# Edge projection of the GINE layers: the bond rows are made once in layer 0, kept in DRAM, and reloaded by every layer

A Trainium2 kernel in raw Bass, reviewed for correctness before it was run.

## The reference

~~~python
import numpy as np
import jax
import jax.numpy as jnp
def _softmax(x, axis=-1):
    return jax.nn.softmax(x, axis=axis)
def _gelu(x):
    return jax.nn.gelu(x, approximate=True)
def _silu(x):
    return jax.nn.silu(x)
def _sigmoid(x):
    return jax.nn.sigmoid(x)
def _layernorm(x, axis=-1, eps=1e-05):
    m = jnp.mean(x, axis=axis, keepdims=True)
    v = jnp.var(x, axis=axis, keepdims=True)
    return (x - m) / jnp.sqrt(v + eps)
def _scatter_add(tgt, idx, src, axis=0):
    return tgt.at[idx].add(src)
def _segment_sum(src, seg, n):
    return jax.ops.segment_sum(src, seg, n)
kernel_name = 'mk_gnn_preln_d4_gnn_r8_354eee'
def setup_inputs(seed: int=0):
    np.random.seed(seed)
    _w = jnp.asarray
    def _rec_inputs():
        import jax
        import jax.numpy as jnp
        _gk = jax.random.key(seed)
        x = -0.000202 + 1 * jax.random.normal(jax.random.fold_in(_gk, 1), (12500, 128), jnp.float32)
        src = jax.random.randint(jax.random.fold_in(_gk, 2), (200000,), 0, 12500, jnp.int32)
        dst = jax.random.randint(jax.random.fold_in(_gk, 3), (200000,), 0, 12500, jnp.int32)
        _o = jnp.argsort(dst, stable=True)
        src = src[_o]
        dst = dst[_o]
        edge_attr_128 = 5.93493e-05 + 1.00006 * jax.random.normal(jax.random.fold_in(_gk, 11), (200000, 128), jnp.float32)
        return (x, src, dst, edge_attr_128)
    x, src, dst, edge_attr_128 = _rec_inputs()
    def _L0_gnn_setup():
        import jax, jax.numpy as jnp
        import numpy as np
        BN_EPS = 1e-05
        def _bn(x, g, b):
            mu = jnp.mean(x, axis=0)
            var = jnp.mean(jnp.square(x - mu), axis=0)
            return g * (x - mu) * jax.lax.rsqrt(var + BN_EPS) + b
        key = jax.random.key(seed)
        ks = jax.random.split(key, 18)
        N, E, Cin, H, L, Cout = (6250, 75000, 128, 128, 3, 128)
        s_in = 1.0 / np.sqrt(Cin)
        s_h = 1.0 / np.sqrt(H)
        s_2h = 1.0 / np.sqrt(2 * H)
        return {'x': jax.random.normal(ks[0], (N, Cin), jnp.float32), 'edge_index': jax.random.randint(ks[1], (2, E), 0, N, jnp.int32), 'edge_attr': jax.random.normal(ks[2], (E, Cin), jnp.float32), 'W_atom': jax.random.normal(ks[3], (Cin, H), jnp.float32) * s_in, 'b_atom': jnp.zeros((H,), jnp.float32), 'W_bond': jax.random.normal(ks[4], (Cin, H), jnp.float32) * s_in, 'b_bond': jnp.zeros((H,), jnp.float32), 'eps': jnp.zeros((L,), jnp.float32), 'W1': jax.random.normal(ks[5], (L, H, 2 * H), jnp.float32) * s_h, 'b1': jnp.zeros((L, 2 * H), jnp.float32), 'g1': jnp.ones((L, 2 * H), jnp.float32), 'be1': jnp.zeros((L, 2 * H), jnp.float32), 'W2': jax.random.normal(ks[6], (L, 2 * H, H), jnp.float32) * s_2h, 'b2': jnp.zeros((L, H), jnp.float32), 'gn': jnp.ones((L, H), jnp.float32), 'bet': jnp.zeros((L, H), jnp.float32), 'W_out': jax.random.normal(ks[7], (H, Cout), jnp.float32) * s_h, 'b_out': jnp.zeros((Cout,), jnp.float32)}
    _L0_gnn_all = _L0_gnn_setup()
    _L0_gnn_in = {k: v for k, v in _L0_gnn_all.items() if k in ('W_atom', 'b_atom', 'W_bond', 'b_bond', 'eps', 'W1', 'b1', 'g1', 'be1', 'W2', 'b2', 'gn', 'bet', 'W_out', 'b_out')}
    del _L0_gnn_all
    def _L1_gnn_setup():
        import jax, jax.numpy as jnp
        import numpy as np
        N_NODES = 12500
        N_EDGES = 78125
        D_IN = 128
        D_OUT = 128
        key = jax.random.key(seed)
        k1, k2, k3, k4, k5 = jax.random.split(key, 5)
        scale = 1.0 / np.sqrt(D_IN)
        x = jax.random.normal(k1, (N_NODES, D_IN), dtype=jnp.float32)
        edge_index = jax.random.randint(k2, (2, N_EDGES), 0, N_NODES, dtype=jnp.int64)
        W_l = jax.random.normal(k3, (D_IN, D_OUT), dtype=jnp.float32) * scale
        b_l = jax.random.normal(k4, (D_OUT,), dtype=jnp.float32) * scale
        W_r = jax.random.normal(k5, (D_IN, D_OUT), dtype=jnp.float32) * scale
        return {'x': x, 'edge_index': edge_index, 'W_l': W_l, 'b_l': b_l, 'W_r': W_r}
    _L1_gnn_all = _L1_gnn_setup()
    _L1_gnn_in = {k: v for k, v in _L1_gnn_all.items() if k in ('W_l', 'b_l', 'W_r')}
    del _L1_gnn_all
    def _L2_gnn_setup():
        import jax, jax.numpy as jnp
        import numpy as np
        N = 12500
        E = 200000
        IN_DIM = 128
        HEADS = 4
        OUT_DIM = 32
        ALPHA = 0.2
        EPS = 1e-08
        key = jax.random.key(seed)
        k1, k2, k3, k4, k5, k6 = jax.random.split(key, 6)
        x = jax.random.normal(k1, (N, IN_DIM), dtype=jnp.float32)
        edge_index = jax.random.randint(k2, (2, E), 0, N, dtype=jnp.int64)
        W = jax.random.normal(k3, (IN_DIM, HEADS * OUT_DIM), dtype=jnp.float32) * (2.0 / IN_DIM) ** 0.5
        A_left = jax.random.normal(k4, (HEADS, OUT_DIM, 1), dtype=jnp.float32) * (2.0 / OUT_DIM) ** 0.5
        A_right = jax.random.normal(k5, (HEADS, OUT_DIM, 1), dtype=jnp.float32) * (2.0 / OUT_DIM) ** 0.5
        residual_projection = jax.random.normal(k6, (IN_DIM, HEADS * OUT_DIM), dtype=jnp.float32) * (2.0 / IN_DIM) ** 0.5
        return {'x': x, 'edge_index': edge_index, 'W': W, 'A_left': A_left, 'A_right': A_right, 'residual_projection': residual_projection}
    _L2_gnn_all = _L2_gnn_setup()
    _L2_gnn_in = {k: v for k, v in _L2_gnn_all.items() if k in ('W', 'A_left', 'A_right', 'residual_projection')}
    del _L2_gnn_all
    def _L3_gnn_setup():
        import jax, jax.numpy as jnp
        import numpy as np
        N_NODES = 6250
        C_IN = 128
        C_OUT = 128
        N_EDGES = 100000
        NEG_SLOPE_GAT = 0.2
        NEG_SLOPE_ACT = 0.01
        EPS = 1e-05
        def _gatv2_block(x, edge_index, W_l, W_r, att, bias, ln_w, ln_b):
            n = x.shape[0]
            loop = jnp.arange(n, dtype=edge_index.dtype)
            src = jnp.concatenate([edge_index[0], loop])
            dst = jnp.concatenate([edge_index[1], loop])
            x_l = x @ W_l
            x_r = x @ W_r
            m = x_l[src] + x_r[dst]
            logits = jax.nn.leaky_relu(m, NEG_SLOPE_GAT) @ att
            seg_max = jax.ops.segment_max(logits, dst, num_segments=n)
            expv = jnp.exp(logits - seg_max[dst])
            denom = jax.ops.segment_sum(expv, dst, num_segments=n)
            alpha = expv / denom[dst]
            out = jax.ops.segment_sum(alpha[:, None] * x_l[src], dst, num_segments=n) + bias
            out = jax.nn.leaky_relu(out, NEG_SLOPE_ACT)
            mu = out.mean()
            out = out - mu
            std = jnp.sqrt((out * out).mean())
            out = out / (std + EPS)
            return out * ln_w + ln_b
        key = jax.random.key(seed)
        ks = jax.random.split(key, 8)
        s_in = 1.0 / np.sqrt(C_IN)
        x = jax.random.normal(ks[0], (N_NODES, C_IN), dtype=jnp.float32)
        edge_index = jax.random.randint(ks[1], (2, N_EDGES), 0, N_NODES, dtype=jnp.int64)
        W_l = jax.random.uniform(ks[2], (C_IN, C_OUT), jnp.float32, -s_in, s_in)
        W_r = jax.random.uniform(ks[3], (C_IN, C_OUT), jnp.float32, -s_in, s_in)
        att = jax.random.uniform(ks[4], (C_OUT,), jnp.float32, -1.0 / np.sqrt(C_OUT), 1.0 / np.sqrt(C_OUT))
        bias = jnp.zeros((C_OUT,), jnp.float32)
        ln_w = jnp.ones((C_OUT,), jnp.float32)
        ln_b = jnp.zeros((C_OUT,), jnp.float32)
        return {'x': x, 'edge_index': edge_index, 'W_l': W_l, 'W_r': W_r, 'att': att, 'bias': bias, 'ln_w': ln_w, 'ln_b': ln_b}
    _L3_gnn_all = _L3_gnn_setup()
    _L3_gnn_in = {k: v for k, v in _L3_gnn_all.items() if k in ('W_l', 'W_r', 'att', 'bias', 'ln_w', 'ln_b')}
    del _L3_gnn_all
    return {'x': x, 'src': src, 'dst': dst, 'edge_attr_128': edge_attr_128, 'L0_gnn_W_atom': _L0_gnn_in['W_atom'], 'L0_gnn_b_atom': _L0_gnn_in['b_atom'], 'L0_gnn_W_bond': _L0_gnn_in['W_bond'], 'L0_gnn_b_bond': _L0_gnn_in['b_bond'], 'L0_gnn_eps': _L0_gnn_in['eps'], 'L0_gnn_W1': _L0_gnn_in['W1'], 'L0_gnn_b1': _L0_gnn_in['b1'], 'L0_gnn_g1': _L0_gnn_in['g1'], 'L0_gnn_be1': _L0_gnn_in['be1'], 'L0_gnn_W2': _L0_gnn_in['W2'], 'L0_gnn_b2': _L0_gnn_in['b2'], 'L0_gnn_gn': _L0_gnn_in['gn'], 'L0_gnn_bet': _L0_gnn_in['bet'], 'L0_gnn_W_out': _L0_gnn_in['W_out'], 'L0_gnn_b_out': _L0_gnn_in['b_out'], 'L1_gnn_W_l': _L1_gnn_in['W_l'], 'L1_gnn_b_l': _L1_gnn_in['b_l'], 'L1_gnn_W_r': _L1_gnn_in['W_r'], 'L2_gnn_W': _L2_gnn_in['W'], 'L2_gnn_A_left': _L2_gnn_in['A_left'], 'L2_gnn_A_right': _L2_gnn_in['A_right'], 'L2_gnn_residual_projection': _L2_gnn_in['residual_projection'], 'L3_gnn_W_l': _L3_gnn_in['W_l'], 'L3_gnn_W_r': _L3_gnn_in['W_r'], 'L3_gnn_att': _L3_gnn_in['att'], 'L3_gnn_bias': _L3_gnn_in['bias'], 'L3_gnn_ln_w': _L3_gnn_in['ln_w'], 'L3_gnn_ln_b': _L3_gnn_in['ln_b']}
def reference(x, src, dst, edge_attr_128, L0_gnn_W_atom, L0_gnn_b_atom, L0_gnn_W_bond, L0_gnn_b_bond, L0_gnn_eps, L0_gnn_W1, L0_gnn_b1, L0_gnn_g1, L0_gnn_be1, L0_gnn_W2, L0_gnn_b2, L0_gnn_gn, L0_gnn_bet, L0_gnn_W_out, L0_gnn_b_out, L1_gnn_W_l, L1_gnn_b_l, L1_gnn_W_r, L2_gnn_W, L2_gnn_A_left, L2_gnn_A_right, L2_gnn_residual_projection, L3_gnn_W_l, L3_gnn_W_r, L3_gnn_att, L3_gnn_bias, L3_gnn_ln_w, L3_gnn_ln_b):
    import jax
    import jax.numpy as jnp
    def _L0_gnn_ref(x, edge_index, edge_attr, W_atom, b_atom, W_bond, b_bond, eps, W1, b1, g1, be1, W2, b2, gn, bet, W_out, b_out):
        import jax, jax.numpy as jnp
        import numpy as np
        BN_EPS = 1e-05
        def _bn(x, g, b):
            mu = jnp.mean(x, axis=0)
            var = jnp.mean(jnp.square(x - mu), axis=0)
            return g * (x - mu) * jax.lax.rsqrt(var + BN_EPS) + b
        N = x.shape[0]
        L = eps.shape[0]
        src, dst = (edge_index[0], edge_index[1])
        h = x @ W_atom + b_atom
        ea = edge_attr @ W_bond + b_bond
        for i in range(L):
            msg = jax.nn.relu(h[src] + ea)
            agg = jax.ops.segment_sum(msg, dst, num_segments=N)
            z = (1.0 + eps[i]) * h + agg
            z = z @ W1[i] + b1[i]
            z = jax.nn.relu(_bn(z, g1[i], be1[i]))
            z = z @ W2[i] + b2[i]
            h = jax.nn.relu(_bn(z, gn[i], bet[i]))
        return h @ W_out + b_out
    def _L1_gnn_ref(x, edge_index, W_l, b_l, W_r):
        import jax, jax.numpy as jnp
        import numpy as np
        N_NODES = 12500
        N_EDGES = 78125
        D_IN = 128
        D_OUT = 128
        src = edge_index[0]
        dst = edge_index[1]
        n = x.shape[0]
        msgs = x[src]
        agg = jax.ops.segment_sum(msgs, dst, num_segments=n)
        deg = jax.ops.segment_sum(jnp.ones_like(dst, dtype=x.dtype), dst, num_segments=n)
        mean = agg / jnp.maximum(deg, 1.0)[:, None]
        return mean @ W_l + b_l + x @ W_r
    def _L2_gnn_ref(x, edge_index, W, A_left, A_right, residual_projection):
        import jax, jax.numpy as jnp
        import numpy as np
        N = 12500
        E = 200000
        IN_DIM = 128
        HEADS = 4
        OUT_DIM = 32
        ALPHA = 0.2
        EPS = 1e-08
        n = x.shape[0]
        H = jnp.matmul(x, W).reshape(n, HEADS, OUT_DIM).transpose(1, 0, 2)
        H_s = jnp.einsum('hnd,hd->hn', H, A_left[..., 0])
        H_t = jnp.einsum('hnd,hd->hn', H, A_right[..., 0])
        src = edge_index[0]
        tgt = edge_index[1]
        s = H_s[:, src] + H_t[:, tgt]
        s = jnp.where(s >= 0, s, ALPHA * s)
        s = jnp.exp(s - jnp.max(s))
        denom = jnp.zeros((HEADS, n), dtype=s.dtype).at[:, src].add(s)
        alpha = s / (denom[:, src] + EPS)
        H_sf = H[:, tgt]
        agg = jnp.zeros((HEADS, n, OUT_DIM), dtype=H.dtype).at[:, src].add(alpha[..., None] * H_sf)
        agg = agg + jnp.matmul(x, residual_projection).reshape(n, HEADS, OUT_DIM).transpose(1, 0, 2)
        res = agg.transpose(1, 0, 2).reshape(n, HEADS * OUT_DIM)
        return jax.nn.elu(res)
    def _L3_gnn_ref(x, edge_index, W_l, W_r, att, bias, ln_w, ln_b):
        import jax, jax.numpy as jnp
        import numpy as np
        N_NODES = 6250
        C_IN = 128
        C_OUT = 128
        N_EDGES = 100000
        NEG_SLOPE_GAT = 0.2
        NEG_SLOPE_ACT = 0.01
        EPS = 1e-05
        def _gatv2_block(x, edge_index, W_l, W_r, att, bias, ln_w, ln_b):
            n = x.shape[0]
            loop = jnp.arange(n, dtype=edge_index.dtype)
            src = jnp.concatenate([edge_index[0], loop])
            dst = jnp.concatenate([edge_index[1], loop])
            x_l = x @ W_l
            x_r = x @ W_r
            m = x_l[src] + x_r[dst]
            logits = jax.nn.leaky_relu(m, NEG_SLOPE_GAT) @ att
            seg_max = jax.ops.segment_max(logits, dst, num_segments=n)
            expv = jnp.exp(logits - seg_max[dst])
            denom = jax.ops.segment_sum(expv, dst, num_segments=n)
            alpha = expv / denom[dst]
            out = jax.ops.segment_sum(alpha[:, None] * x_l[src], dst, num_segments=n) + bias
            out = jax.nn.leaky_relu(out, NEG_SLOPE_ACT)
            mu = out.mean()
            out = out - mu
            std = jnp.sqrt((out * out).mean())
            out = out / (std + EPS)
            return out * ln_w + ln_b
        return _gatv2_block(x, edge_index, W_l, W_r, att, bias, ln_w, ln_b)
    edge_index = jnp.stack([src, dst])
    h = jnp.maximum(_layernorm(x, axis=-1), 0.0)
    x = x + _L0_gnn_ref(h, edge_index, edge_attr_128, L0_gnn_W_atom, L0_gnn_b_atom, L0_gnn_W_bond, L0_gnn_b_bond, L0_gnn_eps, L0_gnn_W1, L0_gnn_b1, L0_gnn_g1, L0_gnn_be1, L0_gnn_W2, L0_gnn_b2, L0_gnn_gn, L0_gnn_bet, L0_gnn_W_out, L0_gnn_b_out)
    h = jnp.maximum(_layernorm(x, axis=-1), 0.0)
    x = x + _L1_gnn_ref(h, edge_index, L1_gnn_W_l, L1_gnn_b_l, L1_gnn_W_r)
    h = jnp.maximum(_layernorm(x, axis=-1), 0.0)
    x = x + _L2_gnn_ref(h, edge_index, L2_gnn_W, L2_gnn_A_left, L2_gnn_A_right, L2_gnn_residual_projection)
    h = jnp.maximum(_layernorm(x, axis=-1), 0.0)
    x = x + _L3_gnn_ref(h, edge_index, L3_gnn_W_l, L3_gnn_W_r, L3_gnn_att, L3_gnn_bias, L3_gnn_ln_w, L3_gnn_ln_b)
    return x
_drawn_inputs = setup_inputs
def setup_inputs(seed=0):
    import zlib
    import numpy as np
    out = dict(_drawn_inputs(seed))
    spreads = {'L0_gnn_b_atom': (0.0, 0.293),
     'L0_gnn_b_bond': (0.0, 0.1),
     'L0_gnn_eps': (0.0, 0.8),
     'L0_gnn_b1': (0.0, 0.8),
     'L0_gnn_g1': (1.0, 0.2),
     'L0_gnn_be1': (0.0, 0.1),
     'L0_gnn_b2': (0.0, 0.8),
     'L0_gnn_gn': (1.0, 0.2),
     'L0_gnn_bet': (0.0, 0.1),
     'L0_gnn_b_out': (0.0, 0.1),
     'L3_gnn_bias': (0.0, 0.1),
     'L3_gnn_ln_w': (1.0, 0.2),
     'L3_gnn_ln_b': (0.0, 0.1)}
    factors = {'L3_gnn_W_r': 8.0, 'L3_gnn_att': 3.244}
    for name, (base, spread) in spreads.items():
        noise = np.random.default_rng([zlib.crc32(name.encode()), seed]).standard_normal(out[name].shape)
        drawn = base * np.exp(spread * noise) if base else spread * noise
        out[name] = jnp.asarray(drawn.astype(out[name].dtype))
    for name, factor in factors.items():
        out[name] = (out[name] * factor).astype(out[name].dtype)
    return out
~~~

## The kernel before

This version passed the check below.

Parts that the change does not touch are left out, as marked.

~~~python
from contextlib import ExitStack, contextmanager
import itertools
import concourse.bass as bass
from concourse import mybir
P = 128
N, E, D = 12500, 200000, 128
BLOCKS = -(-N // P)
NP = BLOCKS * P
TILES = -(-E // P)
UNROLL = 16
G = 4
GROUP = G * P
GROUPS = -(-E // GROUP)
GSTEPS = GROUPS + BLOCKS - 1
KG = -(-GSTEPS // P)
CTL = KG * P
RING = 16
LAG = 4
SORT_ROUNDS = -(-TILES // UNROLL)
TPAD = SORT_ROUNDS * UNROLL
EG = TPAD // G
KT = -(-TPAD // P)
COLS = KT * P
PAD_SRC = NP
PAD_DST = 20000
LAST_ROWS = N - (BLOCKS - 1) * P
W = 132
NB = 7
NR = BLOCKS // NB
L = 3
HID = 256
HEADS = 4
HD = 32
BN_EPS = 1e-5
LN_EPS = 1e-5
REC = TPAD * P
KEY_BITS = 14
KEY_TOP = 1 << 16
KEY_PAD = (1 << KEY_BITS) - 1
SPAN = 2048
LISTS = REC // SPAN
ALU = mybir.AluOpType
ACT = mybir.ActivationFunctionType
F32 = mybir.dt.float32
I32 = mybir.dt.int32
PART = (TPAD + 1) // 2
AX = mybir.AxisListType.X
ds = bass.ds
class Kept:
    pass
class Soft:
    def __init__(self, sem):
        self.sem, self.base = sem, 0
SOFT = []
@contextmanager
def phase(nc, name, sems, soft=()):
    with ExitStack() as ctx:
        names = sems.split() + ["gate"]
        first = SOFT[-1].sem.num + 1
        handles = [nc.alloc_semaphore(f"{name}_{n}", num=first + i) for i, n in enumerate(names)]
        s = {**dict(zip(names, handles)), **dict(zip(dict(soft), SOFT))}
        def sb(n, shape, dt=F32):
            return ctx.enter_context(nc.sbuf_tensor(f"{name}_{n}", shape, dt))
        def ps(n, shape, dt=F32):
            return ctx.enter_context(nc.psum_tensor(f"{name}_{n}", shape, dt))
# ... lines 66 to 70 left out
        for h in handles:
            nc.release_semaphore(h)
def await_(eng, s, sem, value):
# ... lines 74 to 76 left out
    eng.sem_inc(s["gate"], 1)
def wait_soft(eng, soft, value):
    eng.wait_ge(soft.sem, soft.base + value)
def along(ap, n):
    return ap.unsqueeze(2).to_broadcast([ap.shape[0], ap.shape[1], n])
def across(ap, k):
    return ap.unsqueeze(1).to_broadcast([ap.shape[0], k, ap.shape[1]])
def constants(nc, k):
# ... lines 85 to 103 left out
def histogram(nc, k, name, rows_dram, cols_dram, start):
    with phase(nc, name, "firsts v tile fetched sums done", soft={"line": 16}) as (block, s, sb, ps):
# ... lines 106 to 116 left out
        def _(pool):
            pool.wait_ge(s["tile"], 1)
            pool.indirect_dma_start(line[:, :], None, rows_dram, bass.IndirectOffsetOnAxis(
                ap=tile_i[:, 0:1], axis=0)).then_inc(s["line"].sem, 16)
            wait_soft(pool, s["line"], 16)
            pool.sem_inc(s["fetched"], 1)
# ... lines 123 to 149 left out
def group_tables(nc, k, name, start, from_sort):
    with phase(nc, name, "iota v src grp tabled row_in done cnt sums cut split turned out",
# ... lines 152 to 173 left out
        def _(pool):
            nc.gpsimd.iota(line_i[:, :], pattern=[[1, GROUPS]], base=0, channel_multiplier=0).then_inc(s["iota"], 1)
            pool.wait_ge(s["grp"], 1)
            for i in range(KG):
                if i >= 2:
                    pool.wait_ge(s["split"], i - 1)
                pool.indirect_dma_start(raw[:, i % 2, :], None, table, bass.IndirectOffsetOnAxis(
                    ap=grp_i[:, i:i + 1], axis=0)).then_inc(s["rows"].sem, 16)
                wait_soft(pool, s["rows"], 16 * (i + 1))
        @blk.sync
        def _(sp):
# ... lines 185 to 190 left out
            sp.dma_start(k.gblk_dram.rearrange("(i p) -> p i", p=P), blk_i[:, :],
                         allow_slow_non_contiguous=True).then_inc(s["row_in"], 16)
            sp.dma_start(k.gctl_dram.rearrange("(i p) c -> p i c", p=P), ctl[:, :, :],
                         allow_slow_non_contiguous=True).then_inc(s["row_in"], 16)
            sp.wait_ge(s["row_in"], 32)
            sp.dma_start(k.blockrow[:, 0:CTL], k.gblk_dram.rearrange("(a c) -> a c", a=1)).then_inc(s["done"], 16)
# ... lines 197 to 200 left out
        def _(pe):
            pe.wait_ge(s["cnt"], 1)
            nc.tensor.matmul(sums[:, 0:GROUPS], k.ones[:, :], ends[:, :], start=True, stop=True).then_inc(s["sums"], 1)
            for i in range(KG):
                pe.wait_ge(s["split"], i + 1)
# ... lines 206 to 316 left out
SORT = sorting_network()
# ... lines 318 to 320 left out
SORTED, LENT, TURNED = counted(split=4, rise=2, flip=1), counted(split=2, rise=1), counted(turn=1)
# ... lines 322 to 328 left out
SIDE = sort_sides()
def sort_slots(first):
    begin, finish, at = {}, {}, first
    for n, (kind, _, _) in enumerate(SORT):
# ... lines 333 to 338 left out
SORT_FIRST = 6
SORT_BEGIN, SORT_FINISH, SORT_END = sort_slots(SORT_FIRST)
assert SORT_END <= GSTEPS
def sort_before(eng, s, n):
# ... lines 343 to 346 left out
    else:
        eng.wait_ge(s["keyed"], KEYED)
def split_pairs(ap, span, far, up, high):
    return ap.rearrange("p (r d n a j) -> p r d n a j", d=2, a=2, j=far, n=span // (2 * far))[:, :, up, :, high, :]
def rise_pairs(ap, far, high):
    return ap.rearrange("p (n a j) -> p n a j", a=2, j=far)[:, :, high, :]
KEYED = 19
# ... lines 354 to 360 left out
    then(nc.vector.memset(srcf[:, :], float(KEY_PAD)))
    then(nc.vector.memset(dstf[:, :], 0.0))
    then(nc.vector.tensor_scalar(half[:, :], k.iota[:, 0:BLOCKS + 1], float(P), -0.5, ALU.mult, ALU.add))
    for b in range(8):
        nc.vector.tensor_scalar(bits[:, b:b + 1], k.step_i[:, 0:1], b, None, ALU.arith_shift_right).then_inc(s["bit"], 1)
    dve.wait_ge(s["bit"], 8)
    then(nc.vector.tensor_scalar(bits1[:, :], bits[:, :], 1, None, ALU.bitwise_and))
    then(nc.vector.tensor_copy(sign[:, :], bits1[:, :]))
    then(nc.vector.tensor_scalar(sgn[:, :], sign[:, :], -2.0, 1.0, ALU.mult, ALU.add))
    then(nc.vector.tensor_copy(flip[:, 0:1], sgn[:, 0:1]))
    then(nc.vector.tensor_tensor(flip[:, 1:8], sgn[:, 0:7], sgn[:, 1:8], ALU.mult))
    dve.wait_ge(s["lists"], 32)
    then(nc.vector.tensor_copy(srcf[real, :], src_i[real, :]))
    dve.sem_inc(s["histo"], 1)
    then(nc.vector.tensor_scalar(dstf[real, :], dst_i[real, :], float(N - 1), None, ALU.min))
    then(nc.vector.tensor_scalar(keys[:, 1, :], srcf[:, :], float(KEY_TOP), None, ALU.add))
    then(nc.vector.tensor_copy(src_i[:, :], keys[:, 1, :]))
    then(nc.vector.tensor_copy(dst_i[:, :], dstf[:, :]))
    then(nc.vector.tensor_scalar(keys[:, 1, :].bitcast(I32), src_i[:, :], KEY_BITS, None, ALU.logical_shift_left))
    then(nc.vector.tensor_tensor(keys[:, 0, :].bitcast(I32), keys[:, 1, :].bitcast(I32), dst_i[:, :], ALU.bitwise_or))
    dve.sem_inc(s["keyed"], KEYED - done[0])
def program(nc, t, out):
    def sb(name, shape, dt=F32):
        return nc.alloc_sbuf_tensor(name, shape, dt)
    k = Kept()
    first = min(nc.free_semaphores)
    SOFT[:] = [Soft(nc.alloc_semaphore(f"soft{i}", num=first + i)) for i in range(RING)]
    k.ident, k.ones = sb("ident", [P, P]), sb("ones", [P, P])
    k.iota_i, k.iota = sb("iota_i", [P, P], I32), sb("iota", [P, P])
    k.step_i, k.step_f = sb("step_i", [P, KT], I32), sb("step_f", [P, KT])
    k.start_s = sb("start_s", [P, BLOCKS + 1])
    k.zeros = sb("zeros", [P, P])
    k.idx, k.loc = sb("idx", [P, TPAD], I32), sb("loc", [P, KG * P * G])
    k.blockrow, k.tilerow = sb("blockrow", [1, 3 * CTL], I32), sb("tilerow", [1, GROUPS], I32)
    k.acc = sb("acc", [P, BLOCKS * W])
    k.rec_dram = nc.dram_tensor("rec_dram", (REC, 1), I32).ap()
    k.line_dram = nc.dram_tensor("line_dram", (COLS * P,), F32).ap()
    k.seg_dram = nc.dram_tensor("seg_dram", (COLS * P,), F32).ap()
    k.gblk_dram = nc.dram_tensor("gblk_dram", (KG * P,), I32).ap()
    k.gctl_dram = nc.dram_tensor("gctl_dram", (KG * P, 2), I32).ap()
    k.start_d = sb("start_d", [P, BLOCKS + 1])
    k.table = nc.dram_tensor("table", (NP, D), F32).ap()
    k.table_gat = nc.dram_tensor("table_gat", (NP, W), F32).ap()
    k.x_dram = nc.dram_tensor("x_dram", (NP, D), F32).ap()
    k.res_dram = nc.dram_tensor("res_dram", (NP, D), F32).ap()
    k.rows_dram = nc.dram_tensor("rows_dram", (GROUPS, P, G * P), F32).ap()
    k.tables_dram = [nc.dram_tensor("idx_dram", (P, TPAD), I32).ap(), nc.dram_tensor("loc_dram", (P, KG * P * G), F32).ap(),
                     nc.dram_tensor("row_dram", (1, 3 * CTL), I32).ap(), nc.dram_tensor("ends_dram", (1, GROUPS), I32).ap()]
    k.src_rows, k.dst_rows, k.src_cols = t["src_rows"], t["dst_rows"], t["src_cols"]
    k.deg = sb("deg", [P, BLOCKS])
    constants(nc, k)
    histogram(nc, k, "hist_d", t["dst_rows"], t["dst_cols"], k.start_d)
    group_tables(nc, k, "groups", k.start_d, False)
    layers(nc, k, t, out)
def rows_of(dram, i):
    return dram.rearrange("(b p) f -> p b f", p=P)[:, ds(i * NB, NB), :]
def row_vector(v):
    return v.partition_broadcast(P)
class Chain:
    def __init__(self, eng, s, sem, i, per):
        self.eng, self.s, self.sem, self.i, self.per, self.n = eng, s, sem, i, per, 0
    def __call__(self, ins):
        self.n += 1
        ins.then_inc(self.sem, 1)
        await_(self.eng, self.s, self.sem, self.i * self.per + self.n)
    def end(self):
        assert self.n == self.per, (self.n, self.per)
def layer_norm_relu(nc, s, dve, then, i, x, c, sq, st, out):
    then(nc.vector.tensor_reduce(st[:, 0, :], x, AX, ALU.add))
    then(nc.vector.tensor_scalar(st[:, 0, :], st[:, 0, :], 1.0 / D, None, ALU.mult))
    then(nc.vector.tensor_tensor(c, x, along(st[:, 0, :], D), ALU.subtract))
    then(nc.vector.tensor_tensor(sq, c, c, ALU.mult))
    then(nc.vector.tensor_reduce(st[:, 1, :], sq, AX, ALU.add))
    nc.vector.tensor_scalar(st[:, 1, :], st[:, 1, :], 1.0 / D, LN_EPS, ALU.mult, ALU.add).then_inc(s["var"], 1)
    await_(dve, s, s["std"], i + 1)
    then(nc.vector.reciprocal(st[:, 3, :], st[:, 2, :]))
    then(nc.vector.scalar_tensor_tensor(out, c, 0.0, along(st[:, 3, :], D), ALU.max, ALU.mult))
LN_VECTOR = 7
def layer_norm_std(nc, s, act, i, st):
    await_(act, s, s["var"], i + 1)
    nc.scalar.activation(st[:, 2, :], st[:, 1, :], ACT.Sqrt).then_inc(s["std"], 1)
def blocks(ap, stride=P, width=P, n=NB):
    return ap.rearrange("p (b w) -> p b w", w=stride)[:, :, 0:width]
def ln_measure(nc, s, dve, i, x, st, mv, sd):
    q = i % 2
    for b in range(NB):
        nc.vector.bn_stats(st[:, q, b, :], x[:, b, :]).then_inc(s["lstat"], 1)
    dve.wait_ge(s["lstat"], NB * (i + 1))
    for b in range(NB):
        nc.vector.bn_aggr(mv[:, q, b, :], st[:, q, b, :]).then_inc(s["lagg"], 1)
    dve.wait_ge(s["lagg"], NB * (i + 1))
# ... lines 452 to 469 left out
LN_SEMS = "lstat lagg var std lrec nrm hn"
def rows_at(dram, i):
    return dram.rearrange("(b p) f -> p b f", p=P)[:, i * NB:(i + 1) * NB, :]
def acc_at(k, i, width=D, first=0):
    return k.acc[:, i * NB * W:(i + 1) * NB * W].rearrange("p (b w) -> p b w", w=W)[:, :, first:first + width]
def node_input(nc, k, t):
    with phase(nc, "nin", "w x_in0 x_in1 x_in2 x_in3 turned copied prod accd tabbed stored0 stored1 cols " + LN_SEMS,
# ... lines 477 to 517 left out
        def _(dve):
# ... lines 519 to 521 left out
            def results(i):
# ... lines 523 to 526 left out
                nc.vector.scalar_tensor_tensor(acc_at(k, i), prod_at(i), grown[:, 0:1], across(b_acc[:, :], NB),
                                               ALU.mult, ALU.add).then_inc(s["accd"], 1)
            for slot in range(NR + 4):
                if slot < NR:
# ... lines 531 to 540 left out
                if 0 <= slot - 4 < NR:
                    results(slot - 4)
            dve.wait_ge(s["accd"], NR)
        @blk.scalar
        def _(act):
# ... lines 546 to 561 left out
        def _(pe):
# ... lines 563 to 569 left out
            def product(i):
                pe.wait_ge(s["copied"], i + 1)
                if i >= 2:
                    pe.wait_ge(s["accd"], i - 1)
                    pe.wait_ge(s["tabbed"], i - 1)
                for b in range(NB):
# ... lines 576 to 583 left out
            product(NR - 1)
def acc_rows(k, i, width=D, first=0):
    return k.acc[:, ds(i * (NB * W), NB * W)].rearrange("p (b w) -> p b w", w=W)[:, :, first:first + width]
def flat(psum):
    return psum.rearrange("p a b -> p (a b)")
HALVES = ((0, 512), (512, NB * P - 512))
def batch_norm(nc, s, dve, stats, agg, scale, bias, gain, shift, n, first):
    step = [first]
    def then(ins):
# ... lines 593 to 597 left out
    nc.vector.tensor_scalar(agg[:, 0:n, 2], agg[:, 0:n, 1], BN_EPS, None, ALU.add).then_inc(s["bn_var"], 1)
    dve.wait_ge(s["bn_std"], 1 if first == 0 else 2)
    then(nc.vector.reciprocal(agg[:, 0:n, 2], agg[:, 0:n, 3]))
    then(nc.vector.tensor_tensor(scale, agg[:, 0:n, 2], gain, ALU.mult))
# ... lines 602 to 605 left out
def mlp(nc, k, t, layer):
# ... lines 607 to 610 left out
    with phase(nc, f"mlp{layer}", sems) as (block, s, sb, ps):
# ... lines 612 to 640 left out
        NW = 3 + 6 + 3 + 1
        @blk.sync
        def _(sp):
            sp.dma_start(w1[:, :], t["L0_gnn_W1"][layer]).then_inc(s["w"], 16)
            sp.dma_start(w2[:, :, :], t["L0_gnn_W2"][layer].rearrange("(h p) n -> p h n", p=P)).then_inc(s["w"], 16)
            sp.dma_start(eps[:, :], row_vector(t["L0_gnn_eps"])).then_inc(s["w"], 16)
            for n, v in enumerate((t["L0_gnn_b1"], t["L0_gnn_g1"], t["L0_gnn_be1"])):
# ... lines 648 to 650 left out
            for n, v in enumerate((t["L0_gnn_b2"], t["L0_gnn_gn"], t["L0_gnn_bet"])):
                sp.dma_start(cols2[:, n:n + 1], v[layer].rearrange("(p a) -> p a", a=1)).then_inc(s["w"], 16)
            sp.dma_start(b_bond[:, :], row_vector(t["L0_gnn_b_bond"])).then_inc(s["w"], 16)
            if last:
# ... lines 655 to 756 left out
        def _(act):
            def copy(i):
# ... lines 759 to 761 left out
                nc.scalar.copy(zT[:, i % 2, :], turned_at(i)).then_inc(s["copied"], 1)
            def relu(i):
                if i >= 2:
                    act.wait_ge(s["prod"], i - 1)
# ... lines 766 to 819 left out
        def _(dve):
# ... lines 821 to 870 left out
            else:
                nc.vector.tensor_scalar(grown[:, :], eps[:, layer + 1:layer + 2], 1.0, None, ALU.add).then_inc(s["cols"], 1)
                dve.wait_ge(s["cols"], 1)
                for i in range(NR):
                    dve.wait_ge(s["prod"], i + 1)
                    nc.vector.tensor_scalar(acc_at(k, i), blocks(turned_at(i)), grown[:, 0:1], None, ALU.mult
                                            ).then_inc(s["accd"], 1)
                    if i >= 2:
                        dve.wait_ge(s[f"stored{i % 2}"], 16 * (i // 2))
                    nc.vector.tensor_tensor(tab[:, i % 2], blocks(turned_at(i)), across(b_bond[:, :], NB), ALU.add
                                            ).then_inc(s["tabbed"], 1)
                dve.wait_ge(s["accd"], NR)
def slot_counts():
    return {f"gat{q}": 64 * len(range(q, GROUPS, RING)) for q in range(RING)}
def some_registers(eng, name, n):
    return [(eng.alloc_register(f"{name}{j}"), eng.alloc_register(f"{name}{j}_held")) for j in range(n)]
def reload(eng, regs, row, lo, hi):
    n = row.shape[1]
    eng.load([loaded for loaded, _ in regs[0:n]], row)
    for j, (loaded, held) in enumerate(regs[0:n]):
        eng.reg_alu(held, loaded, lo[j % len(lo)], ALU.max)
    return [eng.snap(held, min_val=lo[j % len(lo)], max_val=hi[j % len(hi)]) for j, (_, held) in enumerate(regs[0:n])]
def steps_of(eng, regs, k, st):
    n = min(8, GSTEPS - st)
    both = reload(eng, regs, k.blockrow[0:1, CTL + 2 * st:CTL + 2 * (st + n)], (0, 1), (RING - 1, GROUPS))
    return both[0::2], both[1::2]
def sixteen_steps(eng, regs, held, k, st):
    n = min(16, GSTEPS - st)
    eng.load(regs[0:2 * n], k.blockrow[0:1, CTL + 2 * st:CTL + 2 * (st + n)])
    for j in range(n):
        eng.reg_alu(held[j], regs[2 * j + 1], 1, ALU.max)
    slots = [eng.snap(regs[2 * j], min_val=0, max_val=RING - 1) for j in range(n)]
    return slots, [eng.snap(held[j], min_val=1, max_val=GROUPS) for j in range(n)]
def blocks_of(dve, regs, k, st):
    return reload(dve, regs, k.blockrow[0:1, st:min(GSTEPS, st + 16)], (0,), (BLOCKS - 1,))
def ends_of(sp, regs, k, g):
    return reload(sp, regs, k.tilerow[0:1, g:min(GROUPS, g + 16)], (1,), (GSTEPS,))
def group_hot(nc, k, dve, s, hot, line, st):
    if st >= 4:
        dve.wait_ge(s["seg"], st - 3)
    nc.vector.tensor_tensor(hot[:, st % 4], across(line, G), along(k.loc[:, st * G:(st + 1) * G], P),
                            ALU.is_equal).then_inc(s["hot"], 1)
def group_accumulate(nc, k, dve, s, seg, st, block, width):
    dve.wait_ge(s["seg"], st + 1)
    a = k.acc[:, ds(block * W, width)]
    if st >= 1:
        dve.wait_ge(s["accd"], st)
    nc.vector.tensor_tensor(a, a, seg[:, st % 4, 0:width], ALU.add).then_inc(s["accd"], 1)
def group_sums(nc, pe, s, seg, hot, msg, st, width, ready):
    pe.wait_ge(s["hot"], st + 1)
    pe.wait_ge(s[ready], st + 1)
    if st >= 4:
        pe.wait_ge(s["accd"], st - 3)
    for u in range(G):
        ins = nc.tensor.matmul(seg[:, st % 4, 0:width], hot[:, st % 4, u, :], msg[:, st % 4, u, 0:width],
                               start=u == 0, stop=u == G - 1)
    ins.then_inc(s["seg"], 1)
def edges_gine(nc, k, t, layer):
    with phase(nc, f"gine{layer}", "in0 in1 in2 in3 in4 in5 in6 in7 in8 in9 in10 in11 in12 in13 in14 in15 "
               "w ready lined hot copied bond added relu seg accd", soft=slot_counts()) as (block, s, sb, ps):
        ring = sb("ring", [P, RING, G, P])
        rows = sb("rows", [P, RING, G, P])
        hot, msg = sb("hot", [P, 4, G, P]), sb("msg", [P, 4, G, P])
        w, edge = sb("w", [P, P]), sb("edge", [P, 3, G * P])
        seg, bond, line = ps("seg", [P, 4, 512]), ps("bond", [P, 2, 512]), ps("line", [P, 512])
        loaded = [s[f"in{q}"] for q in range(RING)]
        gat = [s[f"gat{q}"] for q in range(RING)]
        blk = block()
        @blk.sync
        def _(sp):
            regs = some_registers(sp, f"end{layer}_", 16)
            def load(g):
                sp.dma_start(ring[:, g % RING].rearrange("p u f -> p (u f)"), t["edge_t"][g]).then_inc(loaded[g % RING], 16)
            sp.dma_start(w[:, :], t["L0_gnn_W_bond"]).then_inc(s["w"], 16)
            for g in range(RING):
                load(g)
            for g in range(GROUPS):
                wait_soft(sp, gat[g % RING], 64 * (g // RING + 1))
                sp.sem_inc(s["ready"], 1)
                f = g - LAG
                if f >= 0 and f + RING < GROUPS:
                    if f % 16 == 0:
                        ends = ends_of(sp, regs, k, f)
                    await_(sp, s, s["added"], ends[f % 16])
                    load(f + RING)
        @blk.gpsimd
        def _(pool):
            for g in range(GROUPS):
                q = g % RING
                pool.wait_ge(loaded[q], 16 * (g // RING + 1))
                for u in range(G):
                    pool.indirect_dma_start(rows[:, q, u, :], None, k.table, bass.IndirectOffsetOnAxis(
                        ap=k.idx[:, g * G + u:g * G + u + 1], axis=0)).then_inc(gat[q].sem, 16)
            for q in range(RING):
                wait_soft(pool, gat[q], 64 * len(range(q, GROUPS, RING)))
        @blk.scalar
        def _(act):
            ctls = some_registers(act, f"ctl{layer}_", 16)
            held = [None, None]
            def copy_edges(st):
                if st % 8 == 0:
                    held[0], held[1] = steps_of(act, ctls, k, st)
                await_(act, s, s["ready"], held[1][st % 8])
                if st >= 3:
                    act.wait_ge(s["bond"], st - 2)
                nc.scalar.copy(edge[:, st % 3, :], ring[:, ds(held[0][st % 8], 1)].rearrange("p a u f -> p (a u f)")
                               ).then_inc(s["copied"], 1)
            copy_edges(0)
            copy_edges(1)
            for st in range(GSTEPS):
                act.wait_ge(s["added"], st + 1)
                nc.scalar.activation(msg[:, st % 4], msg[:, st % 4], ACT.Relu).then_inc(s["relu"], 1)
                if st + 2 < GSTEPS:
                    copy_edges(st + 2)
        @blk.tensor
        def _(pe):
            pe.wait_ge(s["w"], 16)
            for st in range(-3, GSTEPS):
                n = st + 3
                if n < GSTEPS:
                    pe.wait_ge(s["copied"], n + 1)
                    if n >= 2:
                        pe.wait_ge(s["added"], n - 1)
                    for u in range(G):
                        ins = nc.tensor.matmul(bond[:, n % 2, u * P:(u + 1) * P], edge[:, n % 3, u * P:(u + 1) * P],
                                               w[:, :], start=True, stop=True)
                    ins.then_inc(s["bond"], 1)
                if st >= 0:
                    group_sums(nc, pe, s, seg, hot, msg, st, D, "relu")
        @blk.vector
        def _(dve):
            regs = some_registers(dve, f"blk{layer}_", 16)
            ctls = some_registers(dve, f"ctl{layer}_", 16)
            def add(st, slot):
                dve.wait_ge(s["bond"], st + 1)
                if st >= 4:
                    dve.wait_ge(s["seg"], st - 3)
                nc.vector.tensor_tensor(msg[:, st % 4], rows[:, ds(slot, 1)].rearrange("p a u f -> p (a u) f"),
                                        bond[:, st % 2, :].rearrange("p (u f) -> p u f", f=P), ALU.add
                                        ).then_inc(s["added"], 1)
            nc.vector.tensor_copy(line[:, 0:P], k.iota[:, :]).then_inc(s["lined"], 1)
            dve.wait_ge(s["lined"], 1)
            for st in range(-3, GSTEPS):
                if st >= 0 and st % 16 == 0:
                    where = blocks_of(dve, regs, k, st)
                n = st + 3
                if n < GSTEPS:
                    if n % 8 == 0:
                        slots, _ = steps_of(dve, ctls, k, n)
                    group_hot(nc, k, dve, s, hot, line[:, 0:P], n)
                    add(n, slots[n % 8])
                if st >= 0:
                    group_accumulate(nc, k, dve, s, seg, st, where[st % 16], D)
            dve.wait_ge(s["accd"], GSTEPS)
def edges_mean(nc, k, t):
    with phase(nc, "mean", "ready free one lined hot copied seg accd lists bit keyed histo signs sorted lent turned taken "
               "listed counts sums", soft=slot_counts()) as (block, s, sb, ps):
        rows = sb("rows", [P, RING, G, W])
        hot, msg = sb("hot", [P, 4, G, P]), sb("msg", [P, 4, G, W])
        seg, line = ps("seg", [P, 4, 512]), ps("line", [P, 512])
        keys = sb("keys", [P, 2, SPAN])
        src_i, dst_i = sb("src_i", [P, SPAN], I32), sb("dst_i", [P, SPAN], I32)
        srcf, dstf = sb("srcf", [P, SPAN]), sb("dstf", [P, SPAN])
        half, signs, cnt = (sb(n, [P, BLOCKS + 1]) for n in ("half", "sign_sums", "cnt"))
        bits, bits1 = sb("bits", [P, 8], I32), sb("bits1", [P, 8], I32)
        sign, sgn, flip = sb("sign", [P, 8]), sb("sgn", [P, 8]), sb("flip", [P, 8])
        lent, turn = ps("lent", [P, 2, 512]), ps("turn", [P, 512])
        gat = [s[f"gat{q}"] for q in range(RING)]
        quarter = lambda n: slice(SORT[n][1] * 512, SORT[n][1] * 512 + 512)
        blk = block()
        @blk.sync
        def _(sp):
            regs = some_registers(sp, "end_mean", 16)
            for rows_dram, tile in ((k.src_rows, src_i), (k.dst_rows, dst_i)):
                sp.dma_start(tile[0:LISTS, :], rows_dram.rearrange("(p c) e -> p (c e)", c=SPAN // P)).then_inc(s["lists"], 16)
            for g in range(GROUPS):
                wait_soft(sp, gat[g % RING], 64 * (g // RING + 1))
                sp.sem_inc(s["ready"], 1)
                f = g - LAG
                if f >= 0 and f + RING < GROUPS:
# ... lines 1051 to 1059 left out
        def _(pool):
            for g in range(GROUPS):
# ... lines 1062 to 1064 left out
                for u in range(G):
                    pool.indirect_dma_start(rows[:, q, u, 0:P], None, k.table, bass.IndirectOffsetOnAxis(
                        ap=k.idx[:, g * G + u:g * G + u + 1], axis=0)).then_inc(gat[q].sem, 16)
            for q in range(RING):
                wait_soft(pool, gat[q], 64 * len(range(q, GROUPS, RING)))
        @blk.scalar
        def _(act):
# ... lines 1072 to 1095 left out
            for st in range(GSTEPS):
                if st % 8 == 0:
                    slots, groups = steps_of(act, regs, k, st)
                await_(act, s, s["ready"], groups[st % 8])
                if st >= 4:
                    act.wait_ge(s["seg"], st - 3)
# ... lines 1102 to 1117 left out
        def _(pe):
# ... lines 1119 to 1130 left out
            pe.wait_ge(s["taken"], TURNED[-1])
            nc.tensor.matmul(turn[:, 0:BLOCKS + 1], k.ones[:, :], cnt[:, :], start=True, stop=True).then_inc(s["sums"], 1)
        @blk.vector
        def _(dve):
# ... lines 1135 to 1154 left out
            nc.vector.memset(rows[:, :, :, P:P + 1], 1.0).then_inc(s["one"], 1)
            nc.vector.tensor_copy(line[:, 0:P], k.iota[:, :]).then_inc(s["lined"], 1)
            dve.wait_ge(s["lined"], 1)
            for st in range(3):
                group_hot(nc, k, dve, s, hot, line[:, 0:P], st)
            sort_keys(nc, k, dve, s, keys, src_i, dst_i, srcf, dstf, half, bits, bits1, sign, sgn, flip)
            for st in range(GSTEPS):
# ... lines 1162 to 1171 left out
                group_accumulate(nc, k, dve, s, seg, st, where[st % 16], P + 1)
            dve.wait_ge(s["accd"], GSTEPS)
            dve.wait_ge(s["signs"], BLOCKS + 1)
            nc.vector.tensor_scalar(cnt[:, :], signs[:, :], 0.5, SPAN / 2, ALU.mult, ALU.add).then_inc(s["counts"], 1)
# ... lines 1176 to 1178 left out
MEAN_SLOTS = range(-1, NR + 5)
# ... lines 1180 to 1187 left out
MEAN_TURN_A, MEAN_TURN_H = places(1, -3)
MEAN_SUM, MEAN_RES = places(0, -4)
def node_mean(nc, k, t):
    with phase(nc, "nmean", "w wa cols x_in0 x_in1 x_in2 based turned copied prod scaled summed tab_in hx resd "
# ... lines 1192 to 1213 left out
        def _(sp):
# ... lines 1215 to 1240 left out
            for d in range(4):
                sp.wait_ge(s[f"x_out{d}"], 16 * len(range(d, NR, 4)))
            sp.wait_ge(s["moved"], 1)
            sp.dma_start(k.table_gat[(BLOCKS - 1) * P:NP, D:W], hx[:, BLOCKS - 1, 0:HEADS]).then_inc(s["last"], 16)
# ... lines 1245 to 1392 left out
def edges_gat(nc, k):
    with phase(nc, "gat", "ready free lined masks hot turned copied left step sc best exped scaled seg accd",
# ... lines 1395 to 1416 left out
        def _(pool):
            for g in range(GROUPS):
# ... lines 1419 to 1421 left out
                for u in range(G):
                    pool.indirect_dma_start(rows[:, q, u, :], None, k.table_gat, bass.IndirectOffsetOnAxis(
                        ap=k.idx[:, g * G + u:g * G + u + 1], axis=0)).then_inc(gat[q].sem, 16)
            for q in range(RING):
                wait_soft(pool, gat[q], 64 * len(range(q, GROUPS, RING)))
        @blk.tensor
        def _(pe):
# ... lines 1429 to 1444 left out
            def segment_sums(n):
                pe.wait_ge(s["scaled"], n + 1)
                if n >= 2:
                    pe.wait_ge(s["accd"], n - 1)
                for u in range(G):
                    ins = nc.tensor.matmul(seg[:, n % 2, 0:W], hot[:, n % 4, u, :], part[:, n % 2, u, :],
# ... lines 1451 to 1484 left out
        def _(dve):
            regs = some_registers(dve, "blk_gat", 16)
            ctls = some_registers(dve, "ctl_gat", 16)
            def score(n, slot, group):
                d = n % 2
                lv = left[:, d, 0:G * 8].rearrange("p (u c) -> p u c", c=8)
                dve.wait_ge(s["left"], n + 1)
                await_(dve, s, s["ready"], group)
                nc.vector.tensor_tensor(t0[:, d], rows[:, ds(slot, 1), :, P:W].rearrange("p a u h -> p (a u) h"),
                                        lv[:, :, 0:HEADS], ALU.add).then_inc(s["step"], 1)
# ... lines 1495 to 1512 left out
            def sums_in(st, block):
                dve.wait_ge(s["seg"], st + 1)
                a = k.acc[:, ds(block * W, W)]
                if st >= 1:
                    dve.wait_ge(s["accd"], st)
                nc.vector.tensor_tensor(a, a, seg[:, st % 2, 0:W], ALU.add).then_inc(s["accd"], 1)
            nc.vector.tensor_copy(line[:, 0:P], k.iota[:, :]).then_inc(s["lined"], 1)
            nc.vector.tensor_scalar(k.mask[:, :], k.loc[:, :], 0.0, None, ALU.is_lt).then_inc(s["masks"], 1)
            dve.wait_ge(s["masks"], 1)
# ... lines 1522 to 1525 left out
            dve.wait_ge(s["masks"], 3)
            dve.wait_ge(s["lined"], 1)
            for st in range(-3, GSTEPS):
                if st >= 0 and st % 16 == 0:
# ... lines 1530 to 1539 left out
                if 0 <= n < GSTEPS:
                    keep_maximum(n)
                    scale(n, slots[n % 8])
            dve.wait_ge(s["accd"], GSTEPS)
            dve.wait_ge(s["best"], GSTEPS)
PAIR = 2 * NB
PAIRS = NR // 2
def node_gat(nc, k, t):
    with phase(nc, "ngat", "w once top row low wide x_in0 x_in1 x_in2 res_in0 res_in1 res_in2 divided pre expd grown x1 lstat "
# ... lines 1549 to 1673 left out
        def _(act):
            def exp(i):
# ... lines 1676 to 1678 left out
                nc.scalar.activation(em[:, i % 2], acc_at(k, i), ACT.Exp).then_inc(s["expd"], 1)
            def relu(i):
                if i >= 1:
                    act.wait_ge(s["turned"], i)
# ... lines 1683 to 1721 left out
        def _(pe):
# ... lines 1723 to 1753 left out
            pe.wait_ge(s["top"], 2)
            nc.tensor.matmul(turned[:, 1, 0:1], k.ones[0:1, :], topr[:, :], start=True, stop=True).then_inc(s["row"], 1)
            pe.wait_ge(s["wide"], 1)
            for i in range(NR):
# ... lines 1758 to 1763 left out
def edges_logits(nc, k, t):
    with phase(nc, "logit", "w st0 st1 st2 st3 st4 st5 st6 st7 st8 st9 st10 st11 st12 st13 st14 st15 ready free lined "
# ... lines 1766 to 1777 left out
        def _(sp):
# ... lines 1779 to 1792 left out
            for q in range(RING):
                sp.wait_ge(stored[q], 16 * len(range(q, GROUPS, RING)))
        @blk.gpsimd
        def _(pool):
            for g in range(GROUPS):
# ... lines 1798 to 1800 left out
                for u in range(G):
                    pool.indirect_dma_start(rows[:, q, u, :], None, k.table, bass.IndirectOffsetOnAxis(
                        ap=k.idx[:, g * G + u:g * G + u + 1], axis=0)).then_inc(gat[q].sem, 16)
            for q in range(RING):
                wait_soft(pool, gat[q], 64 * len(range(q, GROUPS, RING)))
        @blk.tensor
        def _(pe):
# ... lines 1808 to 1816 left out
            def sides(n, block, slot, group):
                d = n % 2
                pe.wait_ge(s["copied"], n + 1)
                if n >= 2:
                    pe.wait_ge(s["own"], n - 1)
                await_(pe, s, s["ready"], group)
                for u in range(G):
                    o = mm[:, d, u * P:(u + 1) * P]
# ... lines 1825 to 1858 left out
        def _(dve):
# ... lines 1860 to 1865 left out
            def logits(n, group):
# ... lines 1867 to 1882 left out
                nc.vector.tensor_tensor(a, a, lg[:, d], ALU.add).then_inc(s["d"], 1)
            nc.vector.tensor_copy(line[:, 0:P], k.iota[:, :]).then_inc(s["lined"], 1)
            nc.vector.memset(k.dlog[:, :], 0.0).then_inc(s["lined"], 1)
            nc.vector.tensor_scalar(k.mask[:, :], k.loc[:, :], 0.0, None, ALU.is_ge).then_inc(s["masks"], 1)
            dve.wait_ge(s["masks"], 1)
# ... lines 1888 to 1890 left out
            dve.wait_ge(s["w"], 16)
            nc.vector.tensor_copy(weight[:, 0:P], att[:, :]).then_inc(s["lined"], 1)
            dve.wait_ge(s["lined"], 3)
            for st in range(-3, GSTEPS):
                if st + 3 < GSTEPS:
# ... lines 1896 to 2002 left out
def edges_sum(nc, k):
    with phase(nc, "wsum", "in0 in1 in2 in3 in4 in5 in6 in7 lined hot cols front rear seg accd") as (block, s, sb, ps):
# ... lines 2005 to 2012 left out
        def _(sp):
            for g in range(GROUPS):
                if g >= 8:
                    sp.wait_ge(s["front"], g - 7)
                    sp.wait_ge(s["rear"], g - 7)
                sp.dma_start(rows[:, g % 8].rearrange("p u f -> p (u f)"), k.rows_dram[g]).then_inc(loaded[g % 8], 16)
        @blk.scalar
        def _(act):
# ... lines 2021 to 2196 left out
def layers(nc, k, t, out):
# ... lines 2198 to 2202 left out
    def sb(name, shape):
        return nc.alloc_sbuf_tensor(name, shape, F32)
# ... lines 2205 to 2219 left out
_SMALL = ["L0_gnn_W_atom", "L0_gnn_b_atom", "L0_gnn_W_bond", "L0_gnn_b_bond", "L0_gnn_eps", "L0_gnn_W1", "L0_gnn_b1",
# ... lines 2221 to 2224 left out
def kernel(**inputs):
# ... lines 2226 to 2241 left out
    t = {name: nc.dram_tensor("in_" + name, a.shape, mybir.dt.from_np(a.dtype), kind="ExternalInput").ap()
         for name, a in arrays.items()}
    out = nc.dram_tensor("out_0", (NP, D), F32, kind="ExternalOutput").ap()
# ... lines 2245 to 2248 left out
~~~

## The change

All three GINE layers multiply the same edge features by the same `L0_gnn_W_bond`, so the change does that product only in layer 0. There it streams features through a four-deep SBUF ring, multiplies them into one PSUM bank, copies the result out and stores it in a new DRAM tensor `bond_dram`, running `BOND_AHEAD` groups in front of the consumer. Every layer then loads finished bond rows into the old `ring`, and ScalarE copies the selected group into the two-bank PSUM `bond` tensor for VectorE to add. This takes the per-step bond matmuls off TensorE, and layers 1 and 2 need no projection at all.

~~~diff
--- before.py
+++ after.py
@@ -15,8 +15,9 @@
 KG = -(-GSTEPS // P)
 CTL = KG * P
 RING = 16
 LAG = 4
+BOND_AHEAD = 24
 SORT_ROUNDS = -(-TILES // UNROLL)
 TPAD = SORT_ROUNDS * UNROLL
 EG = TPAD // G
 KT = -(-TPAD // P)
@@ -402,8 +403,9 @@
     k.table = nc.dram_tensor("table", (NP, D), F32).ap()
     k.table_gat = nc.dram_tensor("table_gat", (NP, W), F32).ap()
     k.x_dram = nc.dram_tensor("x_dram", (NP, D), F32).ap()
     k.res_dram = nc.dram_tensor("res_dram", (NP, D), F32).ap()
+    k.bond_dram = nc.dram_tensor("bond_dram", (GROUPS, P, G * P), F32).ap()
     k.rows_dram = nc.dram_tensor("rows_dram", (GROUPS, P, G * P), F32).ap()
     k.tables_dram = [nc.dram_tensor("idx_dram", (P, TPAD), I32).ap(), nc.dram_tensor("loc_dram", (P, KG * P * G), F32).ap(),
                      nc.dram_tensor("row_dram", (1, 3 * CTL), I32).ap(), nc.dram_tensor("ends_dram", (1, GROUPS), I32).ap()]
     k.src_rows, k.dst_rows, k.src_cols = t["src_rows"], t["dst_rows"], t["src_cols"]
@@ -926,23 +928,29 @@
                                start=u == 0, stop=u == G - 1)
     ins.then_inc(s["seg"], 1)
 def edges_gine(nc, k, t, layer):
     with phase(nc, f"gine{layer}", "in0 in1 in2 in3 in4 in5 in6 in7 in8 in9 in10 in11 in12 in13 in14 in15 "
-               "w ready lined hot copied bond added relu seg accd", soft=slot_counts()) as (block, s, sb, ps):
+               "w ft0 ft1 ft2 ft3 put0 put1 put2 put3 made drawn ready lined hot copied added relu seg accd", soft=slot_counts()) as (block, s, sb, ps):
         ring = sb("ring", [P, RING, G, P])
         rows = sb("rows", [P, RING, G, P])
         hot, msg = sb("hot", [P, 4, G, P]), sb("msg", [P, 4, G, P])
-        w, edge = sb("w", [P, P]), sb("edge", [P, 3, G * P])
+        first = layer == 0
+        if first:
+            w = sb("w", [P, P])
+            feat, drawn = sb("feat", [P, 4, G * P]), sb("drawn", [P, 4, G * P])
+            made = ps("made", [P, 512])
         seg, bond, line = ps("seg", [P, 4, 512]), ps("bond", [P, 2, 512]), ps("line", [P, 512])
         loaded = [s[f"in{q}"] for q in range(RING)]
         gat = [s[f"gat{q}"] for q in range(RING)]
+        feat_in, put = [s[f"ft{q}"] for q in range(4)], [s[f"put{q}"] for q in range(4)]
         blk = block()
         @blk.sync
         def _(sp):
             regs = some_registers(sp, f"end{layer}_", 16)
             def load(g):
-                sp.dma_start(ring[:, g % RING].rearrange("p u f -> p (u f)"), t["edge_t"][g]).then_inc(loaded[g % RING], 16)
-            sp.dma_start(w[:, :], t["L0_gnn_W_bond"]).then_inc(s["w"], 16)
+                if first:
+                    sp.wait_ge(put[g % 4], 16 * (g // 4 + 1))
+                sp.dma_start(ring[:, g % RING].rearrange("p u f -> p (u f)"), k.bond_dram[g]).then_inc(loaded[g % RING], 16)
             for g in range(RING):
                 load(g)
             for g in range(GROUPS):
                 wait_soft(sp, gat[g % RING], 64 * (g // RING + 1))
@@ -960,50 +968,75 @@
                 pool.wait_ge(loaded[q], 16 * (g // RING + 1))
                 for u in range(G):
                     pool.indirect_dma_start(rows[:, q, u, :], None, k.table, bass.IndirectOffsetOnAxis(
                         ap=k.idx[:, g * G + u:g * G + u + 1], axis=0)).then_inc(gat[q].sem, 16)
+            if first:
+                for q in range(4):
+                    pool.wait_ge(put[q], 16 * len(range(q, GROUPS, 4)))
             for q in range(RING):
                 wait_soft(pool, gat[q], 64 * len(range(q, GROUPS, RING)))
         @blk.scalar
         def _(act):
             ctls = some_registers(act, f"ctl{layer}_", 16)
             held = [None, None]
-            def copy_edges(st):
+            def load_features(g):
+                act.dma_start(feat[:, g % 4, :], t["edge_t"][g]).then_inc(feat_in[g % 4], 16)
+            def draw_bonds(g):
+                act.wait_ge(s["made"], g + 1)
+                if g >= 4:
+                    act.wait_ge(put[g % 4], 16 * (g // 4))
+                nc.scalar.copy(drawn[:, g % 4, :], made[:, :]).then_inc(s["drawn"], 1)
+                if g + 4 < GROUPS:
+                    load_features(g + 4)
+                act.wait_ge(s["drawn"], g + 1)
+                act.dma_start(k.bond_dram[g], drawn[:, g % 4, :]).then_inc(put[g % 4], 16)
+            def copy_bonds(st):
                 if st % 8 == 0:
                     held[0], held[1] = steps_of(act, ctls, k, st)
                 await_(act, s, s["ready"], held[1][st % 8])
-                if st >= 3:
-                    act.wait_ge(s["bond"], st - 2)
-                nc.scalar.copy(edge[:, st % 3, :], ring[:, ds(held[0][st % 8], 1)].rearrange("p a u f -> p (a u f)")
+                if st >= 2:
+                    act.wait_ge(s["added"], st - 1)
+                nc.scalar.copy(bond[:, st % 2, :], ring[:, ds(held[0][st % 8], 1)].rearrange("p a u f -> p (a u f)")
                                ).then_inc(s["copied"], 1)
-            copy_edges(0)
-            copy_edges(1)
+            if first:
+                act.dma_start(w[:, :], t["L0_gnn_W_bond"]).then_inc(s["w"], 16)
+                for g in range(4):
+                    load_features(g)
+                for g in range(BOND_AHEAD):
+                    draw_bonds(g)
+            copy_bonds(0)
+            copy_bonds(1)
             for st in range(GSTEPS):
+                if first and st + BOND_AHEAD < GROUPS:
+                    draw_bonds(st + BOND_AHEAD)
                 act.wait_ge(s["added"], st + 1)
                 nc.scalar.activation(msg[:, st % 4], msg[:, st % 4], ACT.Relu).then_inc(s["relu"], 1)
                 if st + 2 < GSTEPS:
-                    copy_edges(st + 2)
+                    copy_bonds(st + 2)
         @blk.tensor
         def _(pe):
-            pe.wait_ge(s["w"], 16)
-            for st in range(-3, GSTEPS):
-                n = st + 3
-                if n < GSTEPS:
-                    pe.wait_ge(s["copied"], n + 1)
-                    if n >= 2:
-                        pe.wait_ge(s["added"], n - 1)
-                    for u in range(G):
-                        ins = nc.tensor.matmul(bond[:, n % 2, u * P:(u + 1) * P], edge[:, n % 3, u * P:(u + 1) * P],
-                                               w[:, :], start=True, stop=True)
-                    ins.then_inc(s["bond"], 1)
-                if st >= 0:
-                    group_sums(nc, pe, s, seg, hot, msg, st, D, "relu")
+            def make_bonds(g):
+                pe.wait_ge(feat_in[g % 4], 16 * (g // 4 + 1))
+                if g >= 1:
+                    pe.wait_ge(s["drawn"], g)
+                for u in range(G):
+                    ins = nc.tensor.matmul(made[:, u * P:(u + 1) * P], feat[:, g % 4, u * P:(u + 1) * P], w[:, :],
+                                           start=True, stop=True)
+                ins.then_inc(s["made"], 1)
+            if first:
+                pe.wait_ge(s["w"], 16)
+                for g in range(BOND_AHEAD + 1):
+                    make_bonds(g)
+            for st in range(GSTEPS):
+                if first and st + BOND_AHEAD + 1 < GROUPS:
+                    make_bonds(st + BOND_AHEAD + 1)
+                group_sums(nc, pe, s, seg, hot, msg, st, D, "relu")
         @blk.vector
         def _(dve):
             regs = some_registers(dve, f"blk{layer}_", 16)
             ctls = some_registers(dve, f"ctl{layer}_", 16)
             def add(st, slot):
-                dve.wait_ge(s["bond"], st + 1)
+                dve.wait_ge(s["copied"], st + 1)
                 if st >= 4:
                     dve.wait_ge(s["seg"], st - 3)
                 nc.vector.tensor_tensor(msg[:, st % 4], rows[:, ds(slot, 1)].rearrange("p a u f -> p (a u) f"),
                                         bond[:, st % 2, :].rearrange("p (u f) -> p u f", f=P), ALU.add
~~~

## The check

The check is the build for the chip, then a run in the instruction-level simulator with its race detector on. The run must end, and the outputs must be finite and agree with the reference within bounds. The ways it can end:

A. it passes
B. a data race: two accesses to the same memory (SBUF, PSUM or DRAM) that nothing orders, a PSUM bank conflict among them
C. a semaphore race: a wait that different increments can meet, or an increment or clear that is not ordered with a wait and can change what the wait sees
D. deadlock or hang: instructions wait on each other for ever, whether the build finds the cycle, the simulator stops, or the run times out
E. NaN or inf turns up in an output or on the way
F. wrong values: finite, but they differ from the reference by more than the check allows
G. a read of memory that was never written or still holds another tile's data, or an access out of bounds
H. the build refuses the kernel: no space, an operand or instruction that the hardware rules do not allow, or a check of the builder such as low-precision accumulation
I. the chip stops the program with an error

## The review, before the run

The sizes are GROUPS = 391, GSTEPS = 488, RING = 16 and BOND_AHEAD = 24.

**Progress in layer 0 (riskiest).**
- ACT draws groups 0..23 in the prologue and `st + 24` at step st, so st = 0..366 reaches 390.
- PE makes 0..24 and then `st + 25`, so st = 0..365 reaches 390. Both engines cover all 391 groups.
- ACT step st needs `made` ≥ st+25. PE gives that at its step st-1, after `group_sums(st-2)`. That call needs `relu` ≥ st-1, which ACT finished at step st-2, and `accd` from six steps back.
- PE `make_bonds(st+25)` needs `drawn` ≥ st+25, which ACT gives at step st before its `added` wait. No cycle appears.
- In the prologue, `copy_bonds(0)` and `copy_bonds(1)` need only SP, Pool and stored rows. PE waiting at `make_bonds(25)` does not block them.
- SP's `load(f+16)` comes after `added` ≥ `ends[f]` ≥ f+1. By then ACT has run `copy_bonds(f)`, in step f-2, after drawing f+22. The store that SP waits for is therefore already issued.

**`feat` and `ft0..3`.** The refill for g+4 follows `act.wait_ge(s["made"], g + 1)`, so the matmuls on that slot are done. PE waited for that slot's previous load first, so one DMA is in flight per semaphore. Safe.

**`made`, one bank.** PE waits `drawn` ≥ g before writing group g, and ACT waits `made` ≥ g+1 before reading. Safe.

**`drawn` and `put0..3`.** Slot reuse waits `put[g % 4]` ≥ 16*(g//4), which is exactly the store of g-4. The store itself follows `act.wait_ge(s["drawn"], g + 1)`, so DMA does not overtake the copy. Each threshold can be met only by its own DMA.

**`bond_dram`.** In layer 0 each load waits `16 * (g // 4 + 1)` on the store of the same group. Pool also waits for all stores before the phase ends, with counts 98, 98, 98 and 97. Layers 1 and 2 rely on the phase boundary, as the other DRAM tables do.

**`ring` and `rows`.** The chain from load through Pool's `loaded` wait, the gather and SP's `ready` to ACT is unchanged. Refill waits for `added`. DVE now waits `copied` before adding, so `added` still covers ACT's read of `ring`, and `rows` stays ordered through `ready` and `copied`.

**`bond` PSUM.** ACT writes bank st%2 after `added` ≥ st-1, so the add of st-2 has left it. DVE meanwhile reads the other bank.

**Space.**
- PSUM in layer 0 is 1+4+2+1 = 8 banks, the same count `edges_mean` uses.
- SBUF for the phase is 98,816 bytes per partition, against about 100.9 KB in `edges_mean`, which passed.
- The phase takes 36 semaphores plus 16 soft ones, against 27 before. That looks modest beside 256.
- `bond_dram` is about 102 MB, the same size as `rows_dram`.

**Semaphore names and tails.** No remaining line uses `s["bond"]`. A tensor and a semaphore sharing a name (`w`, `hot`, `seg`) already existed.

**Layout and numerics.** `bond_dram[g]` holds edge by (u f), the shape `ring` takes. The matmul operands are the same fp32 values as before, and the extra copies are exact. The bond bias is still added to the table elsewhere.

**DMA from ACT.** The Trainium skill's "DMA: Bandwidth & Descriptors" page gives plain DMA to SP and ACT alike. The addresses are static and the rows contiguous.

**Least trust.** The layer 0 pipeline between ACT and PE deserves the least, since ACT now does draws, relu, copies and DMA issue in one order. The omitted body of `phase` is the other unseen part.

Chances: A 88%, B 3%, C 2%, D 3%, E 0.5%, F 1%, G 0.5%, H 1.5%, I 0.5%.

Forecast: A.

## The result

The version passed the check. It also gave the right result on a Trainium2 chip.

## Why

The version passed, and it gave the right result on a chip. With 391 groups, 488 steps and `BOND_AHEAD = 24`, the orders below explain it. The slips named here were not run.

**Start of layer 0.** SP calls `load(g)` for groups 0 to 15 before its loop posts the first `ready`. Each load first waits `sp.wait_ge(put[g % 4], 16 * (g // 4 + 1))`. ACT draws groups 0 to 23 before `copy_bonds(0)`, so all 16 stores are issued before ACT first waits on `ready`.

With `BOND_AHEAD` at 15, ACT would stop in `copy_bonds(0)`, which comes before its draw of group 15. SP would stop in `load(15)`, which comes before the first `ready`. Each would then wait for the other.

**Steady state of layer 0.**
- At step st ACT draws group st+24 at the top of the step, before its `added` wait and its relu. It needs `made` ≥ st+25.
- PE makes group st+24 in its step st-1, ahead of `group_sums(st-1)`. The call before that, `group_sums(st-2)`, needs `relu` ≥ st-1, which ACT gave at step st-2.
- If PE had no lead of one group and made group st+24 after `group_sums(st)`, it would need `relu` ≥ st+1. ACT gives that only after drawing st+24, so the two would block.

**Later loads.** SP waits `added` ≥ `ends[f]`, at least f+1, before `load(f + RING)`. An add at step f needs `copy_bonds(f)`, which for f ≥ 2 ACT runs in step f-2, after drawing every group up to f+22. The store of group f+16 has therefore been issued before SP can wait on it.

**The single `made` bank.** PE waits `pe.wait_ge(s["drawn"], g)` and ACT waits `act.wait_ge(s["made"], g + 1)`, so write and read alternate. Without the first wait, PE could overwrite group g-1 while ACT copies it.

**`drawn` and `feat`.**
- The copy into slot g%4 waits 16·(g//4) on `put`, which is the store of group g-4.
- The store waits `act.wait_ge(s["drawn"], g + 1)`. Without that line the DMA could read the slot before the copy had landed.
- The feature refill follows the `made` wait, so the four matmuls that read the slot have ended.
- At most one DMA per `ft` or `put` semaphore is in flight, so none of their thresholds can be met by another transfer.

**PSUM `bond`, `ring` and `rows`.** ACT writes `bond[:, st % 2, :]` after `act.wait_ge(s["added"], st - 1)`, which covers the add of step st-2. VectorE waits `copied` ≥ st+1. Since `added` now follows `copied`, the refill of `ring` after `added` also comes after ACT's read. The gathered `rows` reach VectorE through `ready` and then `copied`.

**Layers 1 and 2.** They skip the `put` wait. Pool waits for all stores in layer 0, 98, 98, 98 and 97 of them by slot, before its part of the phase ends. The passing run supports the phase boundary ordering the rest, though the boundary's own code is not printed.

**Numbers and space.** The features, weight and matmul shapes are unchanged, and the added steps are fp32 copies. Layer 0 uses 8 PSUM banks and 98,816 bytes of SBUF per partition. `edges_mean` uses 8 banks and about 100.9 KB.

The evidence does not settle whether the change is faster, or how small `BOND_AHEAD` may be in a run.

## On a chip

A simulator pass leaves open whether the chip's own timing of the DMA, ACT and PE streams exposes an order the simulator did not meet; here the chip run gave the right result, which closes that for the runs made. This rests on the reported result and on the waits in the code; how many chip runs there were is not shown.

## The review in hindsight

The forecast was right. The deciding step was the count of leads: "ACT step st needs `made` ≥ st+25. PE gives that at its step st-1", together with "By then ACT has run `copy_bonds(f)`, in step f-2, after drawing f+22." With the line on `drawn` that stands between them, those lines rule out cycles between ACT and PE and between SP and ACT in the steady state; the start rests on the prologue line.

The per-slot DMA counts, the PSUM bank count and the SBUF sum also hold when recounted.

One gap is real but small. The review says the prologue copies "need only SP, Pool and stored rows", but does not state the bound this puts on `BOND_AHEAD`: at least the 16 groups that SP loads before its first `ready`. The constant has eight to spare, so the conclusion stands.

## What to carry to other kernels

When a producer is moved ahead of its consumer by a fixed lead, compare the lead with every batch that the consumer's side demands before its first signal, and write out for each engine what precedes each wait in a step. When a matmul is replaced by a stored result, check again each semaphore that used to pass through it, since refills and gathers may have relied on that chain. For a DMA that stores what the same engine has just computed, look for a wait on the compute's own semaphore before the DMA is issued, and for one semaphore per slot in flight.
